# Causal masking of the row-max pass in the attention stage: mask buffers, PE max scores, DVE max reduction

A Trainium2 kernel in raw Bass, reviewed for correctness before it was run.

## The reference

~~~python
import numpy as np
import jax
import jax.numpy as jnp
def _softmax(x, axis=-1):
    return jax.nn.softmax(x, axis=axis)
def _gelu(x):
    return jax.nn.gelu(x, approximate=True)
def _silu(x):
    return jax.nn.silu(x)
def _sigmoid(x):
    return jax.nn.sigmoid(x)
def _layernorm(x, axis=-1, eps=1e-05):
    m = jnp.mean(x, axis=axis, keepdims=True)
    v = jnp.var(x, axis=axis, keepdims=True)
    return (x - m) / jnp.sqrt(v + eps)
def _scatter_add(tgt, idx, src, axis=0):
    return tgt.at[idx].add(src)
def _segment_sum(src, seg, n):
    return jax.ops.segment_sum(src, seg, n)
kernel_name = 'mk_seq_preln_d1_jaxref_r4_1b314d'
def setup_inputs(seed: int=0):
    np.random.seed(seed)
    _w = jnp.asarray
    def _L0_attn_setup():
        import jax, jax.numpy as jnp
        import numpy as np
        N_HEADS = 16
        DIM = 256
        HEAD_DIM = DIM // N_HEADS
        key = jax.random.key(seed)
        k1, k2, k3, k4, k5 = jax.random.split(key, 5)
        x = jax.random.normal(k1, (4, 512, DIM), dtype=jnp.float32)
        s_attn = 1.0 / np.sqrt(DIM)
        W_attn = jax.random.normal(k2, (DIM, 3 * DIM), dtype=jnp.float32) * s_attn
        b_attn = jax.random.normal(k3, (3 * DIM,), dtype=jnp.float32) * 0.02
        W_proj = jax.random.normal(k4, (DIM, DIM), dtype=jnp.float32) * s_attn
        b_proj = jax.random.normal(k5, (DIM,), dtype=jnp.float32) * 0.02
        return {'x': x, 'W_attn': W_attn, 'b_attn': b_attn, 'W_proj': W_proj, 'b_proj': b_proj}
    _L0_attn_in = _L0_attn_setup()
    def _L0_ffn_setup():
        import jax, jax.numpy as jnp
        import numpy as np
        def _bitlinear(x, w_latent):
            scale = jax.lax.stop_gradient(jnp.clip(jnp.mean(jnp.abs(w_latent), axis=1, keepdims=True), 1e-05, None))
            tern = jnp.clip(jnp.round(w_latent / scale), -1.0, 1.0)
            w = w_latent + jax.lax.stop_gradient(tern - w_latent)
            return x @ (w * scale).T
        key = jax.random.key(seed)
        ks = jax.random.split(key, 6)
        dim, hidden, rank = (256, 1024, 16)
        B, S = (4, 1024)
        x = jax.random.normal(ks[0], (B, S, dim), dtype=jnp.float32)
        w_fc = 0.02 * jax.random.normal(ks[1], (hidden, dim), dtype=jnp.float32)
        w_proj = 0.02 * jax.random.normal(ks[2], (dim, hidden), dtype=jnp.float32)
        u = 0.02 * jax.random.normal(ks[3], (hidden, rank), dtype=jnp.float32)
        v = 0.02 * jax.random.normal(ks[4], (rank, dim), dtype=jnp.float32)
        fast_b = jax.random.normal(ks[5], (rank, rank), dtype=jnp.float32)
        gate = jnp.float32(0.05)
        return {'x': x, 'fast_b': fast_b, 'w_fc': w_fc, 'w_proj': w_proj, 'u': u, 'v': v, 'gate': gate}
    _L0_ffn_in = _L0_ffn_setup()
    _d = {'L0_attn_x': _L0_attn_in['x'], 'L0_attn_W_attn': _L0_attn_in['W_attn'], 'L0_attn_b_attn': _L0_attn_in['b_attn'], 'L0_attn_W_proj': _L0_attn_in['W_proj'], 'L0_attn_b_proj': _L0_attn_in['b_proj'], 'L0_ffn_fast_b': _L0_ffn_in['fast_b'], 'L0_ffn_w_fc': _L0_ffn_in['w_fc'], 'L0_ffn_w_proj': _L0_ffn_in['w_proj'], 'L0_ffn_u': _L0_ffn_in['u'], 'L0_ffn_v': _L0_ffn_in['v'], 'L0_ffn_gate': _L0_ffn_in['gate']}
    _x0 = _d['L0_attn_x']
    _d['L0_attn_x'] = jax.random.normal(jax.random.fold_in(jax.random.key(seed), 1), (4, 2048, 256), dtype=_x0.dtype)
    del _x0
    return _d
def reference(L0_attn_x, L0_attn_W_attn, L0_attn_b_attn, L0_attn_W_proj, L0_attn_b_proj, L0_ffn_fast_b, L0_ffn_w_fc, L0_ffn_w_proj, L0_ffn_u, L0_ffn_v, L0_ffn_gate):
    def _L0_attn_ref(x, W_attn, b_attn, W_proj, b_proj):
        import jax, jax.numpy as jnp
        import numpy as np
        N_HEADS = 16
        DIM = 256
        HEAD_DIM = DIM // N_HEADS
        B, S, D = x.shape
        qkv = x @ W_attn + b_attn
        q, k, v = jnp.split(qkv, 3, axis=2)
        def heads(t):
            return t.reshape(B, S, N_HEADS, HEAD_DIM).transpose(0, 2, 1, 3)
        qh, kh, vh = (heads(q), heads(k), heads(v))
        scale = 1.0 / np.sqrt(HEAD_DIM).astype(np.float32)
        scores = jnp.einsum('bhqd,bhkd->bhqk', qh, kh) * scale
        causal = jnp.tril(jnp.ones((S, S), dtype=bool))
        scores = jnp.where(causal, scores, -jnp.inf)
        probs = jax.nn.softmax(scores, axis=-1)
        out = jnp.einsum('bhqk,bhkd->bhqd', probs, vh)
        out = out.transpose(0, 2, 1, 3).reshape(B, S, D)
        return out @ W_proj + b_proj
    def _L0_ffn_ref(x, fast_b, w_fc, w_proj, u, v, gate):
        import jax, jax.numpy as jnp
        import numpy as np
        def _bitlinear(x, w_latent):
            scale = jax.lax.stop_gradient(jnp.clip(jnp.mean(jnp.abs(w_latent), axis=1, keepdims=True), 1e-05, None))
            tern = jnp.clip(jnp.round(w_latent / scale), -1.0, 1.0)
            w = w_latent + jax.lax.stop_gradient(tern - w_latent)
            return x @ (w * scale).T
        h = _bitlinear(x, w_fc) + gate * (x @ v.T @ fast_b.T @ u.T)
        r = jnp.maximum(h, 0.0)
        return _bitlinear(r * r, w_proj)
    x = L0_attn_x
    x = x + _L0_attn_ref(_layernorm(x, axis=-1), L0_attn_W_attn, L0_attn_b_attn, L0_attn_W_proj, L0_attn_b_proj)
    x = x + _L0_ffn_ref(_layernorm(x, axis=-1), L0_ffn_fast_b, L0_ffn_w_fc, L0_ffn_w_proj, L0_ffn_u, L0_ffn_v, L0_ffn_gate)
    return x
_drawn_inputs = setup_inputs
def setup_inputs(seed=0):
    import zlib
    import numpy as np
    out = dict(_drawn_inputs(seed))
    spreads = {}
    factors = {'L0_attn_b_proj': 2.932, 'L0_ffn_fast_b': 8.0, 'L0_ffn_u': 8.0, 'L0_ffn_v': 8.0}
    for name, (base, spread) in spreads.items():
        noise = np.random.default_rng([zlib.crc32(name.encode()), seed]).standard_normal(out[name].shape)
        drawn = base * np.exp(spread * noise) if base else spread * noise
        out[name] = jnp.asarray(drawn.astype(out[name].dtype))
    for name, factor in factors.items():
        out[name] = (out[name] * factor).astype(out[name].dtype)
    return out
~~~

## The kernel before

This version passed the check below.

Parts that the change does not touch are left out, as marked.

~~~python
from contextlib import ExitStack
import concourse.bass as bass
from concourse import mybir
F32 = mybir.dt.float32
F32R = mybir.dt.float32r
BF16 = mybir.dt.bfloat16
ALU = mybir.AluOpType
ACT = mybir.ActivationFunctionType
AX = mybir.AxisListType
P = 128
BATCH, SEQ, DIM = 4, 2048, 256
HEADS = 16
HD = DIM // HEADS
HID = 1024
RANK = 16
SCALE = 0.25
EPS = 1e-5
KD = DIM // P
KH = HID // P
CH = 512
TT = CH // P
NCH = SEQ // CH
GH = 4
GROUPS = HEADS // GH
UNITS = BATCH * GROUPS
KT = SEQ // P
VW = 32
PARTS = 2
MROWS = 2
NEG = -1e30
ROW = 64
Q_PART = [0, 1, 0]
K_PART = [0, 0, 1]
TERMS = len(Q_PART) * HD
PAIRS = GH // 2
BANKS = 3
RING = 6
SLOTS = 2
STEPS = [step for c in range(NCH) for step in
         [(c, 1, [(j, 0, 0, CH)]) for j in range(TT * c + 1)]
         + [(c, 1, [(TT * c + 1, P, 0, 3 * P), (TT * c + 3, 3 * P, 3 * P, P)]), (c, 2, [(TT * c + 2, 2 * P, 0, 2 * P)])]]
NS = len(STEPS)
CHUNK_END = [s + 1 for s in range(NS) if s + 1 == NS or STEPS[s + 1][0] > STEPS[s][0]]
CHUNK_START = [0] + CHUNK_END[:-1]
DIAGONALS = [s for s, (c, _, blocks) in enumerate(STEPS) if blocks[0][0] >= TT * c]
ND = len(DIAGONALS)
PV_BEHIND = 3
SPREAD_AT = 12
def banks_of(s):
    return GH // STEPS[s][1]
MAXES = [item for c in range(NCH) for item in
# ... lines 52 to 55 left out
NM = len(MAXES)
MAX_END = [k + 1 for k in range(NM) if k + 1 == NM or MAXES[k + 1][0] > MAXES[k][0]]
LEAD = 40
ROWS_BEHIND = 6
# ... lines 60 to 66 left out
OPENING = [got for x in range(-LEAD, 0) for got in items_at(x)]
OPENED_ROWS = len([x for what, x in OPENING if what == "rows"])
# ... lines 69 to 77 left out
USES = ring_uses(NS, False)
# ... lines 79 to 89 left out
def split_products(pe, out, stationary, moving, start, stop):
    (sh, sl), (mh, ml) = stationary, moving
    pe.matmul(out, sh, mh, start=start, stop=False)
    pe.matmul(out, sh, ml, start=False, stop=False)
    return pe.matmul(out, sl, mh, start=False, stop=stop)
class Tensors:
    def __init__(self, nc, ctx):
        self.nc, self.ctx = nc, ctx
    def sb(self, name, shape, dt=F32):
        return self.ctx.enter_context(self.nc.sbuf_tensor(name, shape, dt))
    def ps(self, name, shape, dt=F32):
        return self.ctx.enter_context(self.nc.psum_tensor(name, shape, dt))
    def sem(self, name):
        return self.ctx.enter_context(self.nc.semaphore(name))
def build_prep(nc, io, keep):
    with ExitStack() as ctx:
# ... lines 106 to 110 left out
        fc_s, proj_s = t.sb("fc_s", [P, 3, KH]), t.sb("proj_s", [P, 3, KD])
        u_in = t.sb("u_in", [P, KH, RANK])
        u_t = t.sb("u_t", [RANK, HID])
        v_in = t.sb("v_in", [RANK, DIM])
        fast = t.sb("fast", [RANK, RANK])
        fast_t = t.sb("fast_t", [RANK, RANK])
        gate = t.sb("gate", [RANK, 1])
        g_mat = t.sb("g_mat", [RANK, DIM])
        low = t.sb("low", [P, KD, HID])
        w1 = t.sb("w1_sum", [P, KD, HID])
        w_qkv, w_o = t.sb("w_qkv_in", [P, KD, 3 * DIM]), t.sb("w_o_in", [P, KD, DIM])
        scale_rows = t.sb("scale_rows", [P, KD, P])
        mask = t.sb("mask", [P, P])
        ps = t.ps("ps_prep", [P, 8, 512])
        loaded, fc_in, proj_in = t.sem("prep_loaded"), t.sem("fc_in"), t.sem("proj_in")
        masked = t.sem("prep_masked")
        chain = t.sem("prep_chain")
        done_pe = t.sem("prep_pe")
        done_act = t.sem("prep_act")
        block = ctx.enter_context(nc.Block())
        @block.sync
        def _(sp):
            sp.dma_start(fc[:], io["w_fc"].rearrange("(t p) d -> p t d", p=P)).then_inc(fc_in, 16)
            sp.dma_start(proj[:], io["w_proj"].rearrange("(t p) d -> p t d", p=P)).then_inc(proj_in, 16)
            sp.dma_start(u_in[:], io["u"].rearrange("(t p) r -> p t r", p=P)).then_inc(loaded, 16)
            sp.dma_start(v_in[:], io["v"]).then_inc(loaded, 16)
            sp.dma_start(fast[:], io["fast_b"]).then_inc(loaded, 16)
            sp.dma_start(gate[:], io["gate"].partition_broadcast(RANK)).then_inc(loaded, 16)
            sp.dma_start(w_qkv[:], io["W_attn"].rearrange("(k p) n -> p k n", p=P)).then_inc(loaded, 16)
            sp.dma_start(w_o[:], io["W_proj"].rearrange("(k p) n -> p k n", p=P)).then_inc(loaded, 16)
            sp.dma_start(keep["b_v"][:], io["b_attn"][2 * DIM:3 * DIM].partition_broadcast(P)).then_inc(loaded, 16)
            sp.dma_start(keep["b_o"][:], io["b_proj"].partition_broadcast(P)).then_inc(loaded, 16)
            sp.dma_start(keep["b_qk"][:], io["b_attn"][0:2 * DIM].rearrange("(m p) -> p m", p=P),
                         allow_slow_non_contiguous=True).then_inc(loaded, 16)
        @block.gpsimd
        def _(pool):
            pool.memset(keep["ident"][:], 0.0)
            pool.memset(mask[:], 0.0).then_inc(masked, 1)
            pool.wait_ge(masked, 1)
            pool.affine_select(out=keep["ident"][:], in_=keep["ident"][:], compare_op=ALU.not_equal, fill=1.0,
                               base=0, pattern=[[-1, P]], channel_multiplier=1)
            pool.affine_select(out=mask[:], in_=mask[:], compare_op=ALU.is_ge, fill=NEG,
                               base=0, pattern=[[-1, P]], channel_multiplier=1).then_inc(masked, 1)
            pool.wait_ge(masked, 2)
            pool.tensor_copy(keep["ident_h"][:], keep["ident"][:])
            pool.tensor_copy(keep["mask_h"][:], mask[:]).then_inc(masked, 1)
        @block.vector
        def _(dve):
            count = [0]
            def link(ins):
                count[0] += 1
                ins.then_inc(chain, 1)
                dve.wait_ge(chain, count[0])
            def split(dst, src):
                link(dve.tensor_copy(dst[:, 0], src))
                dve.tensor_tensor(dst[:, 1], src, dst[:, 0].bitcast(F32), ALU.subtract).then_inc(chain, 1)
                count[0] += 1
            def ternary(w, a, b, s, tiles, width, scaled):
                mean, half, minus_half = s[:, 0], s[:, 1], s[:, 2]
                link(dve.tensor_reduce(mean, w[:], AX.X, ALU.add, apply_absolute_value=True))
                link(dve.tensor_scalar(mean, mean, 1.0 / width, 1e-5, ALU.mult, ALU.max))
                dve.tensor_scalar(half, mean, 0.5, None, ALU.mult)
                link(dve.tensor_scalar(minus_half, mean, -0.5, None, ALU.mult))
                for n in range(tiles):
                    for dst, bound, side in ((a, half, ALU.is_gt), (b, minus_half, ALU.is_lt)):
                        if scaled:
                            last = dve.tensor_scalar(dst[:, n], w[:, n], bound[:, n:n + 1], mean[:, n:n + 1], side, ALU.mult)
                        else:
                            last = dve.tensor_scalar(dst[:, n], w[:, n], bound[:, n:n + 1], None, side)
                link(last)
                link(dve.tensor_tensor(a[:], a[:], b[:], ALU.subtract))
            dve.wait_ge(fc_in, 16)
            ternary(fc, fc_a, fc_b, fc_s, KH, DIM, True)
            dve.wait_ge(proj_in, 16)
            ternary(proj, proj_a, proj_b, proj_s, KD, HID, False)
            for k in range(KD):
                last = dve.tensor_copy(scale_rows[:, k], proj_s[:, 0, k:k + 1].to_broadcast([P, P]))
# ... lines 188 to 194 left out
            for k in range(KD):
                for half in range(2):
                    dve.wait_ge(done_pe, 4 + 2 * k + half)
                    last = dve.tensor_tensor(w1[:, k, half * 512:half * 512 + 512], ps[:, 4 + 2 * k + half, :],
                                             low[:, k, half * 512:half * 512 + 512], ALU.add)
            link(last)
            split(keep["w1"], w1[:])
# ... lines 202 to 207 left out
        def _(act):
# ... lines 209 to 214 left out
            act.activation(g_mat[:], ps[0:RANK, 3, 0:DIM], ACT.Copy, scale=gate[:, 0:1]).then_inc(done_act, 1)
            act.wait_ge(done_pe, 3)
            for k in range(KD):
                for half in range(2):
                    last = act.copy(low[:, k, half * 512:half * 512 + 512], ps[:, 4 + 2 * k + half, :])
            last.then_inc(done_act, 2)
            act.wait_ge(done_pe, 8)
            for b in range(4):
                act.copy(keep["w2"][:, 2 * b:2 * b + 2].rearrange("p k d -> p (k d)"), ps[:, b])
        @block.tensor
        def _(pe):
            pe.wait_ge(loaded, 16 * 9)
            pe.wait_ge(masked, 3)
            for n in range(KH):
                pe.transpose(ps[0:RANK, n // 4, (n % 4) * P:(n % 4 + 1) * P], u_in[:, n, :], keep["ident"][:])
            pe.transpose(ps[0:RANK, 2, 0:RANK], fast[:], keep["ident"][0:RANK, 0:RANK]).then_inc(done_pe, 1)
            pe.wait_ge(done_act, 1)
            pe.matmul(ps[0:RANK, 3, 0:DIM], fast_t[:], v_in[:], start=True, stop=True).then_inc(done_pe, 1)
            pe.wait_ge(done_act, 2)
            for k in range(KD):
                for half in range(2):
                    last = pe.matmul(ps[:, 4 + 2 * k + half, :], g_mat[:, k * P:(k + 1) * P],
                                     u_t[:, half * 512:half * 512 + 512], start=True, stop=True)
            last.then_inc(done_pe, 1)
            pe.wait_ge(done_act, 4)
            pe.wait_ge(chain, N_TERNARY)
            for k in range(KD):
                for half in range(2):
                    for n in range(4):
                        last = pe.transpose(ps[:, 4 + 2 * k + half, n * P:(n + 1) * P],
                                            fc_a[:, 4 * half + n, k * P:(k + 1) * P], keep["ident"][:])
                    last.then_inc(done_pe, 1)
            for n in range(KH):
                for k in range(KD):
                    col = n * DIM + k * P
                    last = pe.transpose(ps[:, col // 512, col % 512:col % 512 + P],
                                        proj_a[:, k, n * P:(n + 1) * P], keep["ident"][:])
            last.then_inc(done_pe, 1)
            pe.wait_ge(chain, N_SUM)
            for k in range(KD):
                last = pe.transpose(ps[:, 4, k * P:(k + 1) * P], scale_rows[:, k], keep["ident"][:])
            last.then_inc(done_pe, 1)
N_TERNARY = 5 + 5 + 1
N_SUM = N_TERNARY + 1 + 4 + 1
N_PREP = N_SUM + 2 + 1
# ... lines 260 to 262 left out
class Norm:
# ... lines 264 to 273 left out
    def normalise(self, dve, x, xn, n):
# ... lines 275 to 282 left out
        dve.wait_ge(self.chain, base + 2)
        dve.tensor_scalar(self.var[:], self.mv[:, :, 1], EPS, None, ALU.add).then_inc(self.chain, 1)
        dve.wait_ge(self.rooted, n + 1)
        dve.reciprocal(self.rstd[:], self.root[:]).then_inc(self.chain, 1)
# ... lines 287 to 290 left out
        dve.wait_ge(self.chain, base + 6)
        dve.tensor_scalar(self.tmp[:], self.tmp[:], -0.5, 1.5, ALU.mult, ALU.add).then_inc(self.chain, 1)
        dve.wait_ge(self.chain, base + 7)
        dve.tensor_tensor(self.rstd[:], self.rstd[:], self.tmp[:], ALU.mult).then_inc(self.chain, 1)
# ... lines 295 to 301 left out
LN_LINKS = 8
class HalfNorm:
    LINKS = 8
# ... lines 305 to 317 left out
    def variance(self, dve, n):
# ... lines 319 to 323 left out
        dve.wait_ge(self.chain, base + 3)
        dve.tensor_scalar(self.var[:], self.mv[:, :, 1], EPS, None, ALU.add).then_inc(self.chain, 1)
    def take_root(self, act, n):
        act.wait_ge(self.chain, self.LINKS * n + 4)
        act.activation(self.root[:], self.var[:], ACT.Sqrt).then_inc(self.rooted, 1)
    def normalise(self, dve, x, xn, n):
# ... lines 330 to 336 left out
        dve.wait_ge(self.chain, base + 7)
        dve.scalar_tensor_tensor(self.rstd[:], self.tmp[:], 1.5, self.rstd[:], ALU.add, ALU.mult).then_inc(self.chain, 1)
        dve.wait_ge(self.chain, base + 8)
        for t in range(TT):
            last = dve.tensor_scalar(xn[:, t], x[:, t], self.mv[:, t, 0:1], self.rstd[:, t:t + 1], ALU.subtract, ALU.mult)
        return last
def copy_high(act, dst, banks, ready, copied, first):
    for k in range(KD):
        act.wait_ge(ready, first + k + 1)
        act.copy(dst[:, 0, k], banks[:, k]).then_inc(copied, 1)
def copy_low(dve, dst, banks, copied, done, first):
    for k in range(KD):
        dve.wait_ge(copied, first + k + 1)
        dve.tensor_tensor(dst[:, 1, k], banks[:, k], dst[:, 0, k].bitcast(F32), ALU.subtract).then_inc(done, 1)
class Shared:
    def __init__(self, nc, ctx):
        t = Tensors(nc, ctx)
        self.qs, self.ks = t.sb("qs0", [P, NCH, PAIRS, CH], F32R), t.sb("ks0", [P, NCH, PAIRS, CH], F32R)
        self.vs = t.sb("vs0", [P, KT, GH, VW])
        self.v_in = t.sb("v_dense", [P, KT, GH * HD])
        self.probs = t.sb("probs", [P, RING, GH, CH])
        self.ones = t.sb("ones", [ROW, ROW])
        self.ident_half = t.sb("ident_half", [P, 2, P], BF16)
        self.mask_half = t.sb("mask_half", [P, 2, P], BF16)
        self.ones_set, self.fixed_in = t.sem("ones_set"), t.sem("fixed_in")
        self.stack_in = [[t.sem(f"stack_in{i}_{c}") for c in range(NCH)] for i in range(2)]
        self.v_loaded, self.v_ready = t.sem("v_loaded"), t.sem("v_spread")
        self.parts_stored = [t.sem(f"parts_stored{i}") for i in range(2)]
        self.v_stored = [t.sem(f"v_stored{i}") for i in range(2)]
STACKS = [(c, r, slot) for c in range(NCH) for r in range(2) for slot in range(len(Q_PART))]
def load_stack(sp, scr, qs, ks, loaded, n, c, r, slot):
    for dst, name, slots in ((qs, "q", Q_PART), (ks, "k", K_PART)):
        src = scr[name].rearrange("b a (g p r d) (c s) -> b g a c r d p s", p=PAIRS, r=2, d=HD, s=CH)
        from_ = src[n // GROUPS, n % GROUPS, slots[slot], c, r]
        to = ROW * r + slot * HD
        sp.dma_start(dst[to:to + HD, c].bitcast(F32), from_).then_inc(loaded[c], 16)
def load_v(sp, scr, sh, n):
    src = scr["v"].rearrange("b p j (g e) -> b g p j e", g=GROUPS)[n // GROUPS, n % GROUPS]
    sp.dma_start(sh.v_in[:], src).then_inc(sh.v_loaded, 16)
def spread_v(pool, sh, vs):
    pool.tensor_copy(vs[:, :, :, 0:HD], sh.v_in[:].rearrange("p j (h d) -> p j h d", d=HD)).then_inc(sh.v_ready, 1)
def load_ones(act, sh, ks):
    for r in range(2):
        for a in range(MROWS):
            row = ROW * r + TERMS + a
            act.dma_start(ks[row:row + 1].bitcast(F32).rearrange("o c p (x e) -> o (c p x) e", e=ROW), sh.ones[:]).then_inc(sh.fixed_in, 16)
FIXED = 2 * MROWS + 2 * 2 * 2
PRELOAD, PRELOADED = 8, 4
def build_qkv(nc, io, keep, scr, sh):
    with ExitStack() as ctx:
        t = Tensors(nc, ctx)
        x = [t.sb(f"x{i}", [P, TT, DIM]) for i in range(2)]
        xn = [t.sb(f"xn{i}", [P, TT, DIM]) for i in range(2)]
        xn_t = [t.sb(f"xn_t{i}", [P, 2, KD, CH], F32R) for i in range(2)]
        norm = Norm(t, "attn")
        parts = [sh.probs[:, 2 * i:2 * i + 2].rearrange("p a m s -> p m a s").bitcast(F32R) for i in range(2)]
        v_out = [sh.probs[:, 4 + i, 0:2].rearrange("p a (t d) -> p (a t) d", d=DIM) for i in range(2)]
        ps_t = t.ps("ps_t", [P, 2, 512])
        ps_qk = t.ps("ps_qk", [P, 4, 512])
# ... lines 396 to 409 left out
        def _(sp):
            load(sp, 0, 0)
            load(sp, 1, 1)
            def body(n, used, u, left):
                for m in range(4):
                    sp.wait_ge(l_done, 4 * n + m + 1)
                    dst = (scr["q"] if m < KD else scr["k"]).rearrange("b a (f d) (c s) -> b f c d a s", f=KD, s=CH)
                    dst = dst[bass.ts(n // NCH, 1), m % KD, bass.ts(n % NCH, 1)].rearrange("o i d a s -> (o i d) a s")
                    sp.dma_start(dst, parts[u][:, m].bitcast(F32)).then_inc(parts_stored[u], 16)
                sp.wait_ge(v_copied, 2 * n + 2)
                dst = scr["v"].rearrange("b p (c t) d -> b c p t d", c=NCH)[n // NCH, n % NCH]
                sp.dma_start(dst, v_out[u]).then_inc(v_stored[u], 16)
                for stack in STACKS[PRELOADED * max(0, n - PRELOAD):PRELOADED * max(0, n - PRELOAD + 1)]:
                    if stack == STACKS[0]:
# ... lines 424 to 437 left out
        def _(dve):
# ... lines 439 to 446 left out
            def body(n, used, u, left):
# ... lines 448 to 454 left out
                for m in range(4):
                    dve.wait_ge(qk_copied, 4 * n + m + 1)
                    dve.scalar_tensor_tensor(parts[u][:, m, 1], ps_qk[:, m], keep["b_qk"][:, m:m + 1],
                                             parts[u][:, m, 0].bitcast(F32), ALU.add, ALU.subtract).then_inc(l_done, 1)
                for i in range(2):
                    dve.wait_ge(v_ready, 2 * n + i + 1)
                    for s in range(2):
                        last = dve.tensor_tensor(
                            v_out[u][:, 2 * i + s], ps_v[:, i, s * DIM:(s + 1) * DIM], keep["b_v"][:], ALU.add)
                    last.then_inc(v_copied, 1)
            over_chunks(dve, body)
        @block.scalar
        def _(act):
            norm.take_root(act, 0)
            copy_high(act, xn_t[0], ps_t, xt_ready, xt_copied, 0)
            for r in range(2):
                for half in range(2):
                    for dst, src in ((sh.ident_half, keep["ident_h"]), (sh.mask_half, keep["mask_h"])):
                        act.dma_start(dst[ROW * r:ROW * (r + 1), half], src[ROW * half:ROW * (half + 1), :]).then_inc(sh.fixed_in, 16)
            act.wait_ge(sh.ones_set, 1)
            load_ones(act, sh, sh.ks)
            norm.take_root(act, 1)
            def body(n, used, u, left):
                if left >= 2:
                    act.wait_ge(xn_ready, n + 1)
                    load(act, n + 2, u)
                if left >= 1:
                    copy_high(act, xn_t[1 - u], ps_t, xt_ready, xt_copied, KD * (n + 1))
                if left >= 2:
                    norm.take_root(act, n + 2)
                for m in range(4):
# ... lines 486 to 492 left out
        def _(pe):
            def transposes(n, u):
# ... lines 495 to 497 left out
                for k in range(KD):
                    for tt in range(TT):
                        last = pe.transpose(ps_t[:, k, tt * P:(tt + 1) * P], xn[u][:, tt, k * P:(k + 1) * P], keep["ident"][:])
                    last.then_inc(xt_ready, 1)
            transposes(0, 0)
            def body(n, used, u, left):
# ... lines 504 to 513 left out
                for i in range(2):
                    if not zero(n):
                        pe.wait_ge(v_copied, 2 * (n - 1) + i + 1)
                    for s in range(2):
                        tt = 2 * i + s
                        for k in range(KD):
                            last = split_products(pe, ps_v[:, i, s * DIM:(s + 1) * DIM],
                                                  [xn_t[u][:, a, k, tt * P:(tt + 1) * P] for a in range(2)],
                                                  [keep["w_qkv"][:, a, k, 2 * DIM:3 * DIM] for a in range(2)],
                                                  k == 0, k == KD - 1)
                    last.then_inc(v_ready, 1)
            over_chunks(pe, body)
def build_attention(nc, io, keep, scr, sh):
    with ExitStack() as ctx:
        t = Tensors(nc, ctx)
        qs = [sh.qs, t.sb("qs1", [P, NCH, PAIRS, CH], F32R)]
        ks = [sh.ks, t.sb("ks1", [P, NCH, PAIRS, CH], F32R)]
        vs = [sh.vs, t.sb("vs1", [P, KT, GH, VW])]
        probs, ident_half, mask_half, stack_in = sh.probs, sh.ident_half, sh.mask_half, sh.stack_in
        maxes = [t.sb(f"maxes{i}", [P, 2, PAIRS, TT, NCH]) for i in range(2)]
        neg_max = [t.sb(f"neg_max{i}", [P, 2, PAIRS * TT]) for i in range(2)]
        max_parts = [t.sb(f"max_parts{i}", [P, 2, MROWS, PAIRS * TT], F32R) for i in range(2)]
        max_rows = [t.sb(f"max_rows{i}", [MROWS * GH * TT, P], F32R) for i in range(2)]
        acc_sb = [t.sb(f"acc_sb{i}", [P, CH]) for i in range(2)]
        sums = [t.sb(f"sums{i}", [P, GH * CH // P]) for i in range(2)]
        recip = [t.sb(f"recip{i}", [P, GH * CH // P]) for i in range(2)]
        ps_s = t.ps("ps_s", [P, BANKS, CH])
        ps_m = t.ps("ps_m", [P, 2 * SLOTS, CH])
        ps_acc = t.ps("ps_acc", [P, CH])
        ring_filled, ring_taken = t.sem("ring_filled"), t.sem("ring_taken")
        taken_passed, probs_masked = t.sem("taken_passed"), t.sem("probs_masked")
# ... lines 545 to 555 left out
        STACK = 2 * 2 * len(Q_PART)
# ... lines 557 to 576 left out
        def _(sp):
            first_load = PV_BEHIND + 2
            def store_rows(u, c, copied):
                sp.wait_ge(ring_taken, copied)
                for r in range(2):
                    for a in range(MROWS):
                        dst = qs[u][ROW * r + TERMS + a:ROW * r + TERMS + a + 1, c].rearrange("o p (t q) -> o (p t) q", q=P)
                        row = (r * MROWS + a) * PAIRS * TT
                        sp.dma_start(dst.bitcast(F32), max_rows[c % 2][row:row + PAIRS * TT, :].bitcast(F32)).then_inc(rows_in[c % 2], 16)
            def store_acc(n, c):
                sp.wait_ge(acc_copied, NCH * n + c + 1)
# ... lines 588 to 591 left out
                dst = scr["o"].rearrange("b g r (c s) -> b g c r s", s=CH)[bass.ts(n // GROUPS, 1), bass.ts(n % GROUPS, 1), c]
                sp.dma_start(dst.rearrange("o i r s -> (o i r) s"), acc_sb[c % 2][:]).then_inc(acc_stored[c % 2], 16)
            def store_recip(n, c):
                sp.wait_ge(recip_done, NCH * n + c + 1)
                dst = scr["r"].rearrange("b g h (c x e) -> b g c h x e", c=NCH, x=VW)[bass.ts(n // GROUPS, 1), bass.ts(n % GROUPS, 1), c]
                sp.dma_start(dst.rearrange("o i h x e -> (o i h) x e"), recip[c % 2][:]).then_inc(recip_stored[c % 2], 16)
            for i in range(2):
                sp.wait_ge(sh.parts_stored[i], 16 * 4 * BATCH * NCH // 2)
# ... lines 600 to 631 left out
        def _(pool):
# ... lines 633 to 639 left out
            def split_max(n, c):
# ... lines 641 to 643 left out
                pool.tensor_tensor(max_parts[c % 2][:, :, 1], neg_max[c % 2][:], max_parts[c % 2][:, :, 0].bitcast(F32),
                                   ALU.subtract).then_inc(max_parted, 1)
            def mask(n, s, last):
                c, heads, blocks = STEPS[s]
                await_(n, ring_taken, scores_taken(n, s, last), taken_passed)
# ... lines 649 to 671 left out
        def _(act):
            load_ones(act, sh, ks[1])
            def copy_rows(n, c, filled, k):
                act.wait_ge(ring_filled, filled)
                if not early(n, c):
                    act.wait_ge(rows_in[c % 2], 16 * 2 * MROWS * halves(n, c))
                act.copy(max_rows[c % 2][:], ps_s[0:MROWS * GH * TT, k % BANKS, 0:P]).then_inc(ring_taken, 1)
            def copy_acc(n, c):
                act.wait_ge(pv_done, NS * n + CHUNK_END[c])
# ... lines 681 to 685 left out
            for what, x in OPENING:
                if what == "rows":
                    copy_rows(0, x[1], opened + 1, opened)
                    opened += 1
            def body(n, u, first, last):
                k = 0
                for s in range(NS):
                    if not first or s >= RING:
                        act.wait_ge(pv_done, NS * n + s - RING + 1)
                    for what, x in order(s, last):
                        if what == "bank":
# ... lines 697 to 700 left out
                            act.wait_ge(ring_filled, taken(n, k))
                            act.activation(probs[:, s % RING, x], ps_s[:, k % BANKS], ACT.Exp).then_inc(ring_taken, 1)
                            k += 1
                        elif what == "rows":
                            unit, _, c = unit_of(x, n, u)
                            copy_rows(unit, c, taken(n, k), k)
                            k += 1
                    if at := ended(s, PV_BEHIND, n, first):
                        copy_acc(*at)
                if last:
                    copy_acc(n, NCH - 1)
            over_units(act, body)
        @block.vector
        def _(dve):
            def reduce_max(n, k):
                c, pieces = MAXES[k]
                slot = k % SLOTS
                dve.wait_ge(slot_filled, NM * n + k + 1)
                if pieces[0][4] == pieces[-1][4]:
                    (_, tt, i, _, width) = pieces[0]
                    pairs = slice(pieces[0][0], pieces[-1][0] + 1)
                    banks = ps_m[:, 2 * slot:2 * slot + 2].rearrange("q r (p x) -> q r p x", x=width)
                    last = dve.tensor_reduce(maxes[c % 2][:, :, pairs, tt, i], banks, AX.X, ALU.max)
                else:
                    for p, tt, i, col, width in pieces:
                        last = dve.tensor_reduce(maxes[c % 2][:, :, p, tt, i], ps_m[:, 2 * slot:2 * slot + 2, col:col + width],
                                                 AX.X, ALU.max)
                last.then_inc(slot_freed, 1)
            def find_max(n, c):
                dve.wait_ge(slot_freed, NM * n + MAX_END[c])
                dve.tensor_reduce(neg_max[c % 2][:], maxes[c % 2][:, :, :, :, 0:c + 1].rearrange("q r p t i -> q r (p t) i"),
                                  AX.X, ALU.max, negate=True).then_inc(max_found, 1)
            def invert(n, c):
                dve.wait_ge(sums_in[c % 2], 16 * GH * (halves(n, c) + 1))
                if not early(n, c):
                    dve.wait_ge(recip_stored[c % 2], 16 * halves(n, c))
                dve.reciprocal(recip[c % 2][:], sums[c % 2][:]).then_inc(recip_done, 1)
            for what, x in OPENING:
                if what == "item":
# ... lines 740 to 757 left out
        def _(pe):
            def form_max(n, par, k):
                c, pieces = MAXES[k]
                slot = k % SLOTS
                if not (isinstance(n, int) and NM * n + k < SLOTS):
                    pe.wait_ge(slot_freed, NM * n + k - SLOTS + 1)
                if k in [0] + MAX_END:
                    pe.wait_ge(stack_in[par][c], uses(n, par, 16 * STACK))
                for p, tt, i, col, width in pieces:
                    for r in range(2):
                        rows = slice(ROW * r, ROW * r + TERMS)
                        last = pe.matmul(ps_m[:, 2 * slot + r, col:col + width], qs[par][rows, c, p, tt * P:(tt + 1) * P],
                                         ks[par][rows, i, p, 0:width], start=True, stop=(i < c), skip_group_check=True)
                    if i == c:
                        for half in range(2):
                            for r in range(2):
                                rows = slice(ROW * r, ROW * (r + 1))
                                last = pe.matmul(ps_m[:, 2 * slot + r, col + width - P:col + width], ident_half[rows, half],
                                                 mask_half[rows, half], start=False, stop=(half == 1), skip_group_check=True)
                last.then_inc(slot_filled, 1)
            def turn_rows(n, c, k):
                pe.wait_ge(max_parted, 2 * NCH * n + 2 * (c + 1))
                pe.transpose(ps_s[0:MROWS * GH * TT, k % BANKS, 0:P],
                             max_parts[c % 2][:].bitcast(F32).rearrange("p r a x -> p (r a x)"), keep["ident"][:]).then_inc(ring_filled, 1)
            def await_bank(n, k, first):
                if k >= BANKS:
                    pe.wait_ge(ring_taken, taken(n, k - BANKS))
                elif not first:
                    pe.wait_ge(ring_taken, taken(n, -1 - (USES - 1 - k) % BANKS))
                elif k < OPENED_ROWS:
                    pe.wait_ge(ring_taken, k + 1)
            def scores(n, u, s, bank, k):
                c, heads, blocks = STEPS[s]
                if n == 1 and s == 0 and bank == 0:
                    pe.wait_ge(sh.fixed_in, 16 * (FIXED + 2 * MROWS))
                if s in CHUNK_START and bank == 0:
                    pe.wait_ge(rows_in[c % 2], 16 * 2 * MROWS * (halves(n, c) + 1))
                for x in range(heads):
                    p, r = (bank + 2 * x) // 2, bank % 2
                    rows = slice(ROW * r, ROW * r + TERMS + MROWS)
                    for j, q0, col, width in blocks:
                        at = CH // heads * x + col
                        last = pe.matmul(ps_s[:, k % BANKS, at:at + width], ks[u][rows, j // TT, p, j % TT * P:(j % TT + 1) * P],
                                         qs[u][rows, c, p, q0:q0 + width], start=True, stop=True, skip_group_check=True)
                last.then_inc(ring_filled, 1)
            def values(n, u, s, last_unit):
# ... lines 804 to 820 left out
            MASKS = sum(len(STEPS[i][2]) for i in DIAGONALS)
            pe.wait_ge(sh.fixed_in, 16 * FIXED)
            opened = 0
            for what, x in OPENING:
# ... lines 825 to 852 left out
CHUNKS = BATCH * NCH
TURN_AT = 3
DVE_SQUARES = 6
PROJECTED = (1, 4)
HALF_FOLLOWS = (2, 5)
ROOT_BEHIND = 6
def build_mlp(nc, io, keep, scr):
    with ExitStack() as ctx:
# ... lines 861 to 898 left out
        def _(sp):
            def load(n, u):
                at = bass.ts(n // NCH, 1), bass.ts(n % NCH, 1)
                for k in range(KD):
                    rows = o_dram[k][at].rearrange("o i h e s -> (o i h) e s")[:, 0:HD]
                    sp.dma_start(o_in[u][:, k], rows).then_inc(o_loaded[u], 16)
                    rows = r_dram[k][at].rearrange("o i h (x s) -> (o i h) x s", x=1)
                    sp.dma_start(r_in[u][:, k], rows.to_broadcast([KD * GH, HD, CH])).then_inc(o_loaded[u], 16)
                sp.dma_start(x[u][:], x_dram[bass.ts(n, 1)].rearrange("o p t d -> (o p) t d")).then_inc(x_loaded[u], 16)
            def store(n, u):
# ... lines 909 to 950 left out
        def _(dve):
# ... lines 952 to 956 left out
            def residual(n, i):
# ... lines 958 to 960 left out
                if n >= 2:
                    dve.wait_ge(y_done, 2 * (n - 2) + i + 1)
                dve.tensor_tensor(flat(x1[u], i), ps_o[:, i], flat(x[u], i), ALU.add).then_inc(x1_ready, 1)
                dve.wait_ge(x1_ready, 2 * n + i + 1)
                norm.half_stats(dve, x1[u], i)
            def finish(n, i):
# ... lines 967 to 973 left out
                dve.wait_ge(y_scaled, 2 * n + i + 1)
                dve.tensor_tensor(flat(y[u], i), flat(y_sb, i), flat(x1[u], i), ALU.add).then_inc(y_done, 1)
            copy_low(dve, o_t, o_in[0], o_copied, o_split, 0)
            for i in range(2):
# ... lines 978 to 1024 left out
        def _(pe):
# ... lines 1026 to 1043 left out
            def second_layer(n, i, tiles):
                if n > 0 and 0 in tiles:
                    pe.wait_ge(y_scaled, 2 * (n - 1) + i + 1)
                for m in tiles:
                    pe.wait_ge(low_done, KH * n + m + 1)
                    for tt in (2 * i, 2 * i + 1):
                        for a in range(2):
                            last = pe.matmul(ps_y[:, i, (tt % 2) * DIM:(tt % 2 + 1) * DIM], hid[:, a, m, tt * P:(tt + 1) * P],
                                             keep["w2"][:, m], start=(m == 0 and a == 0 and tt % 2 == 0),
                                             stop=(m == KH - 1 and a == 1), skip_group_check=True)
                if KH - 1 in tiles:
                    last.then_inc(y_ready, 1)
# ... lines 1056 to 1074 left out
def build_layer(nc, io):
    with ExitStack() as ctx:
        t = Tensors(nc, ctx)
        keep = {
            "w_qkv": t.sb("w_qkv", [P, 2, KD, 3 * DIM], F32R),
            "w_o": t.sb("w_o", [P, 2, KD, DIM], F32R),
            "w1": t.sb("w1", [P, 2, KD, HID], F32R),
            "w2": t.sb("w2", [P, KH, DIM], F32R),
            "s_out": t.sb("s_out", [P, DIM]),
            "b_qk": t.sb("b_qk", [P, 2 * KD]),
            "b_v": t.sb("b_v", [P, DIM]),
            "b_o": t.sb("b_o", [P, DIM]),
            "ident": t.sb("ident", [P, P]),
            "ident_h": t.sb("ident_h", [P, P], BF16),
            "mask_h": t.sb("mask_h", [P, P], BF16),
        }
        scr = {
            "q": nc.dram_tensor("q_scr", [BATCH, PARTS, DIM, SEQ], F32).ap(),
            "k": nc.dram_tensor("k_scr", [BATCH, PARTS, DIM, SEQ], F32).ap(),
            "v": nc.dram_tensor("v_scr", [BATCH, P, KT, DIM], F32).ap(),
            "o": nc.dram_tensor("o_scr", [BATCH, GROUPS, GH * VW, SEQ], F32).ap(),
            "r": nc.dram_tensor("r_scr", [BATCH, GROUPS, GH, SEQ], F32).ap(),
        }
        build_prep(nc, io, keep)
        with ExitStack() as shared:
            sh = Shared(nc, shared)
            build_qkv(nc, io, keep, scr, sh)
            build_attention(nc, io, keep, scr, sh)
        build_mlp(nc, io, keep, scr)
_INS = {
# ... lines 1105 to 1108 left out
def kernel(**inputs):
# ... lines 1110 to 1112 left out
    from concourse.bass_utils import run_bass_kernel_spmd as _run
    nc = _bacc.Bacc("TRN2", target_bir_lowering=False, num_devices=1)
    arrays, io = {}, {}
    for name, short in _INS.items():
# ... lines 1117 to 1119 left out
        io[short] = nc.dram_tensor(f"in_{name}", a.shape, _mybir.dt.from_np(a.dtype), kind="ExternalInput").ap()
    io["out"] = nc.dram_tensor("out", (BATCH, SEQ, DIM), F32, kind="ExternalOutput").ap()
# ... lines 1122 to 1125 left out
~~~

## The change

The row-max pass used to apply the causal mask on TensorE, accumulating bf16 identity-times-mask products into the diagonal score blocks. The change moves that work to VectorE. One fp32 mask of width CH is zero except for a triangular last 128 columns, and a fused `tensor_tensor_reduce` adds it to the scores while taking the maximum. The bf16 identity and mask copies, their eight DMAs and the extra matmuls all go away. Off-diagonal blocks keep the plain `tensor_reduce`.

~~~diff
--- before.py
+++ after.py
@@ -119,9 +119,8 @@
         low = t.sb("low", [P, KD, HID])
         w1 = t.sb("w1_sum", [P, KD, HID])
         w_qkv, w_o = t.sb("w_qkv_in", [P, KD, 3 * DIM]), t.sb("w_o_in", [P, KD, DIM])
         scale_rows = t.sb("scale_rows", [P, KD, P])
-        mask = t.sb("mask", [P, P])
         ps = t.ps("ps_prep", [P, 8, 512])
         loaded, fc_in, proj_in = t.sem("prep_loaded"), t.sem("fc_in"), t.sem("proj_in")
         masked = t.sem("prep_masked")
         chain = t.sem("prep_chain")
@@ -144,17 +143,14 @@
                          allow_slow_non_contiguous=True).then_inc(loaded, 16)
         @block.gpsimd
         def _(pool):
             pool.memset(keep["ident"][:], 0.0)
-            pool.memset(mask[:], 0.0).then_inc(masked, 1)
+            pool.memset(keep["mask"][:], 0.0).then_inc(masked, 1)
             pool.wait_ge(masked, 1)
             pool.affine_select(out=keep["ident"][:], in_=keep["ident"][:], compare_op=ALU.not_equal, fill=1.0,
                                base=0, pattern=[[-1, P]], channel_multiplier=1)
-            pool.affine_select(out=mask[:], in_=mask[:], compare_op=ALU.is_ge, fill=NEG,
+            pool.affine_select(out=keep["mask"][:, CH - P:], in_=keep["mask"][:, CH - P:], compare_op=ALU.is_ge, fill=NEG,
                                base=0, pattern=[[-1, P]], channel_multiplier=1).then_inc(masked, 1)
-            pool.wait_ge(masked, 2)
-            pool.tensor_copy(keep["ident_h"][:], keep["ident"][:])
-            pool.tensor_copy(keep["mask_h"][:], mask[:]).then_inc(masked, 1)
         @block.vector
         def _(dve):
             count = [0]
             def link(ins):
@@ -223,9 +219,9 @@
                 act.copy(keep["w2"][:, 2 * b:2 * b + 2].rearrange("p k d -> p (k d)"), ps[:, b])
         @block.tensor
         def _(pe):
             pe.wait_ge(loaded, 16 * 9)
-            pe.wait_ge(masked, 3)
+            pe.wait_ge(masked, 2)
             for n in range(KH):
                 pe.transpose(ps[0:RANK, n // 4, (n % 4) * P:(n % 4 + 1) * P], u_in[:, n, :], keep["ident"][:])
             pe.transpose(ps[0:RANK, 2, 0:RANK], fast[:], keep["ident"][0:RANK, 0:RANK]).then_inc(done_pe, 1)
             pe.wait_ge(done_act, 1)
@@ -355,10 +351,8 @@
         self.vs = t.sb("vs0", [P, KT, GH, VW])
         self.v_in = t.sb("v_dense", [P, KT, GH * HD])
         self.probs = t.sb("probs", [P, RING, GH, CH])
         self.ones = t.sb("ones", [ROW, ROW])
-        self.ident_half = t.sb("ident_half", [P, 2, P], BF16)
-        self.mask_half = t.sb("mask_half", [P, 2, P], BF16)
         self.ones_set, self.fixed_in = t.sem("ones_set"), t.sem("fixed_in")
         self.stack_in = [[t.sem(f"stack_in{i}_{c}") for c in range(NCH)] for i in range(2)]
         self.v_loaded, self.v_ready = t.sem("v_loaded"), t.sem("v_spread")
         self.parts_stored = [t.sem(f"parts_stored{i}") for i in range(2)]
@@ -379,9 +373,9 @@
     for r in range(2):
         for a in range(MROWS):
             row = ROW * r + TERMS + a
             act.dma_start(ks[row:row + 1].bitcast(F32).rearrange("o c p (x e) -> o (c p x) e", e=ROW), sh.ones[:]).then_inc(sh.fixed_in, 16)
-FIXED = 2 * MROWS + 2 * 2 * 2
+FIXED = 2 * MROWS
 PRELOAD, PRELOADED = 8, 4
 def build_qkv(nc, io, keep, scr, sh):
     with ExitStack() as ctx:
         t = Tensors(nc, ctx)
@@ -466,12 +460,8 @@
         @block.scalar
         def _(act):
             norm.take_root(act, 0)
             copy_high(act, xn_t[0], ps_t, xt_ready, xt_copied, 0)
-            for r in range(2):
-                for half in range(2):
-                    for dst, src in ((sh.ident_half, keep["ident_h"]), (sh.mask_half, keep["mask_h"])):
-                        act.dma_start(dst[ROW * r:ROW * (r + 1), half], src[ROW * half:ROW * (half + 1), :]).then_inc(sh.fixed_in, 16)
             act.wait_ge(sh.ones_set, 1)
             load_ones(act, sh, sh.ks)
             norm.take_root(act, 1)
             def body(n, used, u, left):
@@ -528,9 +518,10 @@
         t = Tensors(nc, ctx)
         qs = [sh.qs, t.sb("qs1", [P, NCH, PAIRS, CH], F32R)]
         ks = [sh.ks, t.sb("ks1", [P, NCH, PAIRS, CH], F32R)]
         vs = [sh.vs, t.sb("vs1", [P, KT, GH, VW])]
-        probs, ident_half, mask_half, stack_in = sh.probs, sh.ident_half, sh.mask_half, sh.stack_in
+        probs, stack_in = sh.probs, sh.stack_in
+        sums_masked = t.sb("sums_masked", [P, CH])
         maxes = [t.sb(f"maxes{i}", [P, 2, PAIRS, TT, NCH]) for i in range(2)]
         neg_max = [t.sb(f"neg_max{i}", [P, 2, PAIRS * TT]) for i in range(2)]
         max_parts = [t.sb(f"max_parts{i}", [P, 2, MROWS, PAIRS * TT], F32R) for i in range(2)]
         max_rows = [t.sb(f"max_rows{i}", [MROWS * GH * TT, P], F32R) for i in range(2)]
@@ -715,17 +706,17 @@
             def reduce_max(n, k):
                 c, pieces = MAXES[k]
                 slot = k % SLOTS
                 dve.wait_ge(slot_filled, NM * n + k + 1)
-                if pieces[0][4] == pieces[-1][4]:
-                    (_, tt, i, _, width) = pieces[0]
-                    pairs = slice(pieces[0][0], pieces[-1][0] + 1)
-                    banks = ps_m[:, 2 * slot:2 * slot + 2].rearrange("q r (p x) -> q r p x", x=width)
-                    last = dve.tensor_reduce(maxes[c % 2][:, :, pairs, tt, i], banks, AX.X, ALU.max)
+                if pieces[0][2] < c:
+                    (p, tt, i, _, _), = pieces
+                    last = dve.tensor_reduce(maxes[c % 2][:, :, p, tt, i], ps_m[:, 2 * slot:2 * slot + 2], AX.X, ALU.max)
                 else:
                     for p, tt, i, col, width in pieces:
-                        last = dve.tensor_reduce(maxes[c % 2][:, :, p, tt, i], ps_m[:, 2 * slot:2 * slot + 2, col:col + width],
-                                                 AX.X, ALU.max)
+                        for r in range(2):
+                            last = dve.tensor_tensor_reduce(sums_masked[:, 0:width], ps_m[:, 2 * slot + r, col:col + width],
+                                                            keep["mask"][:, CH - width:], 1.0, NEG, ALU.add, ALU.max,
+                                                            maxes[c % 2][:, r, p, tt, i:i + 1])
                 last.then_inc(slot_freed, 1)
             def find_max(n, c):
                 dve.wait_ge(slot_freed, NM * n + MAX_END[c])
                 dve.tensor_reduce(neg_max[c % 2][:], maxes[c % 2][:, :, :, :, 0:c + 1].rearrange("q r p t i -> q r (p t) i"),
@@ -766,15 +757,9 @@
                 for p, tt, i, col, width in pieces:
                     for r in range(2):
                         rows = slice(ROW * r, ROW * r + TERMS)
                         last = pe.matmul(ps_m[:, 2 * slot + r, col:col + width], qs[par][rows, c, p, tt * P:(tt + 1) * P],
-                                         ks[par][rows, i, p, 0:width], start=True, stop=(i < c), skip_group_check=True)
-                    if i == c:
-                        for half in range(2):
-                            for r in range(2):
-                                rows = slice(ROW * r, ROW * (r + 1))
-                                last = pe.matmul(ps_m[:, 2 * slot + r, col + width - P:col + width], ident_half[rows, half],
-                                                 mask_half[rows, half], start=False, stop=(half == 1), skip_group_check=True)
+                                         ks[par][rows, i, p, 0:width], start=True, stop=True, skip_group_check=True)
                 last.then_inc(slot_filled, 1)
             def turn_rows(n, c, k):
                 pe.wait_ge(max_parted, 2 * NCH * n + 2 * (c + 1))
                 pe.transpose(ps_s[0:MROWS * GH * TT, k % BANKS, 0:P],
@@ -1084,10 +1069,9 @@
             "b_qk": t.sb("b_qk", [P, 2 * KD]),
             "b_v": t.sb("b_v", [P, DIM]),
             "b_o": t.sb("b_o", [P, DIM]),
             "ident": t.sb("ident", [P, P]),
-            "ident_h": t.sb("ident_h", [P, P], BF16),
-            "mask_h": t.sb("mask_h", [P, P], BF16),
+            "mask": t.sb("mask", [P, CH]),
         }
         scr = {
             "q": nc.dram_tensor("q_scr", [BATCH, PARTS, DIM, SEQ], F32).ap(),
             "k": nc.dram_tensor("k_scr", [BATCH, PARTS, DIM, SEQ], F32).ap(),
~~~

## The check

The check is the build for the chip, then a run in the instruction-level simulator with its race detector on. The run must end, and the outputs must be finite and agree with the reference within bounds. The ways it can end:

A. it passes
B. a data race: two accesses to the same memory (SBUF, PSUM or DRAM) that nothing orders, a PSUM bank conflict among them
C. a semaphore race: a wait that different increments can meet, or an increment or clear that is not ordered with a wait and can change what the wait sees
D. deadlock or hang: instructions wait on each other for ever, whether the build finds the cycle, the simulator stops, or the run times out
E. NaN or inf turns up in an output or on the way
F. wrong values: finite, but they differ from the reference by more than the check allows
G. a read of memory that was never written or still holds another tile's data, or an access out of bounds
H. the build refuses the kernel: no space, an operand or instruction that the hardware rules do not allow, or a check of the builder such as low-precision accumulation
I. the chip stops the program with an error

## The review, before the run

**Scratch output of the fused reduction (least trust).** `sums_masked = t.sb("sums_masked", [P, CH])` is a single buffer. Every diagonal `dve.tensor_tensor_reduce(sums_masked[:, 0:width], ...)` writes it from column 0.
- Inside `for p, tt, i, col, width in pieces: for r in range(2):` there is no wait. The r=0 and r=1 instructions write the same bytes back to back, and an item with two pieces makes four such writes.
- The only increment, `last.then_inc(slot_freed, 1)`, follows the last write. The `slot_filled` wait comes before the first.
- Nothing reads the data, so the values cannot suffer. The question is whether program order on VectorE counts as ordering.
- The Trainium skill's VectorE page says the drain between DVE instructions is no data fence for a same-engine read after write. It does not settle write after write.
- The rest of the kernel waits even on its own engine. `link` waits after each DVE step. `residual` waits on `y_done`, which DVE's own `finish` increments, before rewriting the `x1[u]` that `finish` read. That is a same-engine write after read.
- No visible line leaves two overlapping DVE writes unordered. This one does.

**`maxes`.** Each [P, 1] accumulator target is distinct in r, p, tt and i. `find_max` still waits `slot_freed` up to `MAX_END[c]`, so its read is ordered. Safe.

**`ps_m` slots.** PE waits `slot_freed` before refilling a slot, and DVE waits `slot_filled` before reading. There is still one increment of each per item. Safe.

**PSUM flags.** Every product now uses `start=True, stop=True` and nothing accumulates. A second piece clears only the written-bits of the first, not its data. Safe.

**Mask geometry.** A diagonal piece has width (tt+1)·128, and `keep["mask"][:, CH - width:]` ends in the triangular block. The select keeps partition − column ≥ 0 and otherwise fills −1e30. For tt=0 only the triangle is used; for tt=3 there are 384 zeros and then the triangle. Correct.

**Off-diagonal unpacking.** `(p, tt, i, _, _), = pieces` needs exactly one piece. An off-diagonal block spans all 512 keys and so fills its bank, so one piece is all that fits. Both banks are fully written before `ps_m[:, 2 * slot:2 * slot + 2]` is reduced. Safe.

**`masked`.** There are two increments, and PE waits for 2. The identity select precedes the counted mask select on the same engine, the pattern used before. PE then signals DVE through `done_pe`, which also orders the mask for attention. Safe.

**`fixed_in`.** `load_ones` makes 2·MROWS = 4 DMAs per call, so FIXED = 4 gives waits of 64 and then 128. Attention's second `load_ones` could also raise the count, but the earlier 12-then-16 arrangement had the same shape. Safe relative to the passing version.

**Space.** `keep` is about 46.6 KB per partition, the shared buffers 94.5 KB and attention's own 49.3 KB. The total is about 190 KB, a rise of 2.5 KB, against roughly 208 KiB usable. `keep` adds 1.5 KB to the MLP stage, whose buffers are not all visible.

**Operand rules.** The instruction takes one PSUM input and one SBUF input, both starting at partition 0. The skill's PSUM page allows at most one tensor input from PSUM. All dtypes are fp32. The positional order (scale, scalar, op0, op1, accumulator) follows the style of `tensor_scalar` but cannot be confirmed here, so some build risk remains.

**Numerics.** Adding −1e30 in fp32 is finite and cannot win a row maximum, because each row keeps its diagonal key. Starting the maximum at NEG is neutral.

Every other suspicion closes on a line. The overlapping scratch writes do not, and the code's own habit suggests the detector asks for a semaphore there.

A 0.34, B 0.50, C 0.02, D 0.02, E 0.01, F 0.02, G 0.01, H 0.07, I 0.01

Forecast: B

## The result

The version failed with a data race.

~~~text
RaceCondition: Single-core race (core 0)
WRITE(sums_masked) without proper synchronization with prior op WRITE(sums_masked) which is DVE instruction #494, but this WRITE is only synchronized with DVE instructions through #493.
Prior Instruction I-10317 : DVE TENSOR_TENSOR_REDUCE_ADD_MAX wait:S[slot_filled]>=1 out=[dt.float32@sums_masked_set:[[512, 128], [1, 512]], dt.float32@maxes0_set+12:[[64, 128], [1, 1]]] in=[dt.float32@ps_m_set:[[2048, 128], [1, 512]], dt.float32@mask_set:[[512, 128], [1, 512]], -1000000000000000000000000000000, 1] isa_opcode=174 verify=True op_name=TENSOR_TENSOR_REDUCE_ADD_MAX rd1_en=True subdim=0 shape=CustomDveShape.TTSS imm2=0.0 row=1 perf_max=0 stateful=False 
Current Instruction I-10318 : DVE TENSOR_TENSOR_REDUCE_ADD_MAX out=[dt.float32@sums_masked_set:[[512, 128], [1, 512]], dt.float32@maxes0_set+44:[[64, 128], [1, 1]]] in=[dt.float32@ps_m_set+512:[[2048, 128], [1, 512]], dt.float32@mask_set:[[512, 128], [1, 512]], -1000000000000000000000000000000, 1] isa_opcode=174 verify=True op_name=TENSOR_TENSOR_REDUCE_ADD_MAX rd1_en=True subdim=0 shape=CustomDveShape.TTSS imm2=0.0 row=1 perf_max=0 stateful=False 
~~~

## The repair

A later version passed the same check. Against the failing version:

~~~diff
--- before.py
+++ after.py
@@ -514,19 +514,19 @@
                     last.then_inc(v_ready, 1)
             over_chunks(pe, body)
 def build_attention(nc, io, keep, scr, sh):
     with ExitStack() as ctx:
         t = Tensors(nc, ctx)
         qs = [sh.qs, t.sb("qs1", [P, NCH, PAIRS, CH], F32R)]
         ks = [sh.ks, t.sb("ks1", [P, NCH, PAIRS, CH], F32R)]
         vs = [sh.vs, t.sb("vs1", [P, KT, GH, VW])]
         probs, stack_in = sh.probs, sh.stack_in
-        sums_masked = t.sb("sums_masked", [P, CH])
+        sums_masked = t.sb("sums_masked", [P, 4, CH])
         maxes = [t.sb(f"maxes{i}", [P, 2, PAIRS, TT, NCH]) for i in range(2)]
         neg_max = [t.sb(f"neg_max{i}", [P, 2, PAIRS * TT]) for i in range(2)]
         max_parts = [t.sb(f"max_parts{i}", [P, 2, MROWS, PAIRS * TT], F32R) for i in range(2)]
         max_rows = [t.sb(f"max_rows{i}", [MROWS * GH * TT, P], F32R) for i in range(2)]
         acc_sb = [t.sb(f"acc_sb{i}", [P, CH]) for i in range(2)]
         sums = [t.sb(f"sums{i}", [P, GH * CH // P]) for i in range(2)]
         recip = [t.sb(f"recip{i}", [P, GH * CH // P]) for i in range(2)]
         ps_s = t.ps("ps_s", [P, BANKS, CH])
         ps_m = t.ps("ps_m", [P, 2 * SLOTS, CH])
@@ -705,21 +705,23 @@
         def _(dve):
             def reduce_max(n, k):
                 c, pieces = MAXES[k]
                 slot = k % SLOTS
                 dve.wait_ge(slot_filled, NM * n + k + 1)
                 if pieces[0][2] < c:
                     (p, tt, i, _, _), = pieces
                     last = dve.tensor_reduce(maxes[c % 2][:, :, p, tt, i], ps_m[:, 2 * slot:2 * slot + 2], AX.X, ALU.max)
                 else:
+                    if NM * n + k > 0:
+                        dve.wait_ge(slot_freed, NM * n + k)
                     for p, tt, i, col, width in pieces:
                         for r in range(2):
-                            last = dve.tensor_tensor_reduce(sums_masked[:, 0:width], ps_m[:, 2 * slot + r, col:col + width],
+                            last = dve.tensor_tensor_reduce(sums_masked[:, 2 * pieces.index((p, tt, i, col, width)) + r, 0:width], ps_m[:, 2 * slot + r, col:col + width],
                                                             keep["mask"][:, CH - width:], 1.0, NEG, ALU.add, ALU.max,
                                                             maxes[c % 2][:, r, p, tt, i:i + 1])
                 last.then_inc(slot_freed, 1)
             def find_max(n, c):
                 dve.wait_ge(slot_freed, NM * n + MAX_END[c])
                 dve.tensor_reduce(neg_max[c % 2][:], maxes[c % 2][:, :, :, :, 0:c + 1].rearrange("q r p t i -> q r (p t) i"),
                                   AX.X, ALU.max, negate=True).then_inc(max_found, 1)
             def invert(n, c):
                 dve.wait_ge(sums_in[c % 2], 16 * GH * (halves(n, c) + 1))
~~~

## Which parts matter

Each of these was run through the same check:

- only the part of the repair at lines 523 to 523 (from `sums_masked = t.sb("sums_masked", [P, CH])`) of the failing version: was refused by the build ("IndexError: slice (Some(0), Some(512), None) for dimension 1 is out of range [0, 4] for [128, 4, 512] /   line 1086, in build_layer: build_attention(nc, io, keep, scr, sh) /   line 704, in build_attention: @block.vector")
- only the part of the repair at lines 714 to 716 (from `for p, tt, i, col, width in pieces:`) of the failing version: was refused by the build ("IndexError: too many indices for AP: access pattern is 2-dimensional, but 3 were indexed /   line 1088, in build_layer: build_attention(nc, io, keep, scr, sh) /   line 704, in build_attention: @block.vector")

## Why

**The fault.** The change gives VectorE a scratch output: `sums_masked = t.sb("sums_masked", [P, CH])`. Every diagonal reduction writes it from column 0, through `dve.tensor_tensor_reduce(sums_masked[:, 0:width], ...)`. The loop `for r in range(2):` issues these writes back to back. Only the last one of an item carries an increment, `last.then_inc(slot_freed, 1)`, and nothing waits between them.

**How the message arises.** The prior instruction carries `wait:S[slot_filled]>=1`. The code waits for `NM * n + k + 1`, so this is n = 0, k = 0, the first max item.
- `maxes` holds 2·2·4·4 = 64 floats per partition. Its offset is 32r + 16p + 4tt + i.
- The prior instruction writes offset 12: r = 0, p = 0, tt = 3, i = 0. The current one writes offset 44: r = 1 with the same p, tt and i.
- The inputs agree: `ps_m` offsets 0 and 512 are the two banks of slot 0. The mask starts at 0 because the width is 512.

Both instructions therefore write all 512 columns of `sums_masked`. The second has no wait, so it is ordered only after DVE instructions through #493, while the first is #494. The checker does not accept program order alone on one engine as ordering between these writes. The `maxes` outputs are distinct and are not the complaint. The old reductions in `reduce_max` wrote only to `maxes`, so they shared no such scratch.

**The repair within an item.** The buffer becomes `[P, 4, CH]`, and each write takes row `2 * pieces.index(...) + r`. Two pieces with two values of r fill four distinct rows, so no two writes of one item overlap. This removes the reported pair.

**The repair between items.** The next diagonal item uses the same rows, so `dve.wait_ge(slot_freed, NM * n + k)` is added before it. That count is reached only when item k − 1 has made its increment. Inside a chunk the waits shown do not cover it (`find_max` waits for the count at a chunk's end):
- PE fills item k after waiting for `NM * n + k - SLOTS + 1`, which is k − 1 increments at n = 0. So `slot_filled` vouches for items only through k − 2.
- For k = 0 and 1 of the first unit, PE skips that wait altogether.
- Chunk 0 has only diagonal blocks, 2·(128 + 256 + 384 + 512) = 2560 columns. At 512 columns a bank it needs at least five items, so items 0 and 1 are both diagonal and would collide.

For k = 0 at n = 0 there is no earlier item, hence `if NM * n + k > 0`.

**Cure or silence.** The repair really separates or orders every pair of writes, so it cures the race.

**What the runs settle.** Either edited place alone was refused by the build with an IndexError, because the shape and the index must change together. The second place contains both the new wait and the new index, so no run isolates the wait. That it is needed rests on the counting above, not run. Another way, not run, is to keep one row and wait on a DVE semaphore after each write. The mask geometry, the PE flags, `masked` and `FIXED` are untouched by the repair and are in the passing version.

## On a chip

Probably only the checker objects. By the code, `sums_masked` is a name new in the change whose only use is as this output, so whichever write lands last, no value depends on it. The VectorE page's measured hazard is a stale same-engine read after write; nothing shown measures two overlapping writes by successive VectorE instructions on a chip.

## The review in hindsight

The review was right. The deciding step was to ask what orders two writes of one scratch buffer on the same engine: "The r=0 and r=1 instructions write the same bytes back to back". That is exactly the reported pair. It then used the kernel's own habit as evidence that the detector wants a semaphore even on one engine, citing `link` and the `y_done` wait in `residual`.

There is one real gap. It examined only the writes within an item. "The `slot_filled` wait comes before the first" leaves open what that wait proves about the previous item. Counting `NM * n + k - SLOTS + 1` in `form_max` shows it vouches only through item k − 2, so adjacent diagonal items of a chunk also collide. A fix drawn from the review alone, one row per r and per piece, would have left that collision; the repair adds a wait for it.

## What to carry to other kernels

When a plain reduction becomes a fused instruction with a full-size elementwise output, treat that throwaway output as a buffer with writers to order, even though nothing reads it. The race detector here does not take program order on VectorE as ordering between two overlapping writes. Check that writes with no wait between them go to different regions. Then count whether the existing semaphores cover the previous trip: a double-buffer handshake with the producer by itself proves completion only up to the item that last held the slot being reused, not of the items after it.
